# A change to a kernel

A Trainium2 kernel in raw Bass. Each change is traced through the code before it is run; then its result is given, and at the end why.

## The reference

~~~python
import numpy as np
import jax
import jax.numpy as jnp
def _softmax(x, axis=-1):
    return jax.nn.softmax(x, axis=axis)
def _gelu(x):
    return jax.nn.gelu(x, approximate=True)
def _silu(x):
    return jax.nn.silu(x)
def _sigmoid(x):
    return jax.nn.sigmoid(x)
def _layernorm(x, axis=-1, eps=1e-05):
    m = jnp.mean(x, axis=axis, keepdims=True)
    v = jnp.var(x, axis=axis, keepdims=True)
    return (x - m) / jnp.sqrt(v + eps)
def _scatter_add(tgt, idx, src, axis=0):
    return tgt.at[idx].add(src)
def _segment_sum(src, seg, n):
    return jax.ops.segment_sum(src, seg, n)
kernel_name = 'mk_xattn_ffn_d1_seqx_r8_f024b9'
def setup_inputs(seed: int=0):
    np.random.seed(seed)
    _w = jnp.asarray
    def _rec_inputs():
        import jax
        import jax.numpy as jnp
        _rk = jax.random.key(seed)
        x = 7.22e-05 + 1 * jax.random.normal(jax.random.fold_in(_rk, 1), (8, 256, 256), jnp.float32)
        _lenS = 256 - jax.random.randint(jax.random.fold_in(_rk, 7), (8,), 0, max(1, 256 // 4) + 1, jnp.int32)
        _lenS2 = 64 - jax.random.randint(jax.random.fold_in(_rk, 8), (8,), 0, max(1, 64 // 4) + 1, jnp.int32)
        _ctx_512P = jax.random.normal(jax.random.fold_in(_rk, 11), (8, 16, 64), jnp.float32)
        _ctx_512c = jax.random.dirichlet(jax.random.fold_in(_rk, 511), 0.3 * jnp.ones((16,), jnp.float32), (8, 64))
        _ctx_512t = jnp.einsum('bsk,bkd->bsd', _ctx_512c, _ctx_512P)
        _ctx_512t = _ctx_512t * jax.lax.rsqrt(jnp.mean(jnp.square(_ctx_512t)) + 1e-12) * 0.953939
        ctx_512 = -0.000514642 + 1.00011 * (_ctx_512t + 0.3 * jax.random.normal(jax.random.fold_in(_rk, 611), (8, 64, 64), jnp.float32))
        return (x, ctx_512)
    x, ctx_512 = _rec_inputs()
    def _L0_xattn_setup():
        import jax, jax.numpy as jnp
        import numpy as np
        B, S, H, NH, L = (2, 256, 256, 16, 64)
        HD = H // NH
        key = jax.random.key(seed)
        k1, k2, k3, k4, k5 = jax.random.split(key, 5)
        scale = 0.02
        return {'q': jax.random.normal(k1, (B, S, H), dtype=jnp.float32), 'latent_kv': jax.random.normal(k2, (B, S, L), dtype=jnp.float32), 'Wq': jax.random.normal(k3, (H, H), dtype=jnp.float32) * scale, 'Wkv_expand': jax.random.normal(k4, (2 * H, L), dtype=jnp.float32) * scale, 'Wout': jax.random.normal(k5, (H, H), dtype=jnp.float32) * scale}
    _L0_xattn_all = _L0_xattn_setup()
    _L0_xattn_in = {k: v for k, v in _L0_xattn_all.items() if k in ('Wq', 'Wkv_expand', 'Wout')}
    del _L0_xattn_all
    def _L0_ffn_setup():
        import jax, jax.numpy as jnp
        import numpy as np
        EPS = 1e-08
        def _rmsnorm(x, g):
            return g * (x * jax.lax.rsqrt(jnp.mean(x * x, axis=-1, keepdims=True) + EPS))
        def _act_quant(x):
            scale = 127.0 / jnp.clip(jnp.max(jnp.abs(x), axis=-1, keepdims=True), 0.0001, None)
            y = jnp.clip(jnp.round(x * scale), -128, 127) / scale
            return x + jax.lax.stop_gradient(y - x)
        def _ternary_quant(w):
            s = jnp.mean(jnp.abs(w))
            wq = jnp.round(jnp.tanh(w / (s + EPS))) * jnp.arctanh(s)
            return w + jax.lax.stop_gradient(wq - w)
        def _linear_bit(x, w, g):
            xq = _act_quant(_rmsnorm(x, g))
            wq = _ternary_quant(w)
            return jnp.einsum('bsd,od->bso', xq, wq)
        key = jax.random.key(seed)
        k = jax.random.split(key, 4)
        B, S, D, H = (4, 256, 256, 1024)
        std_up = float(np.sqrt(2.0 / (D + H)))
        std_dn = float(np.sqrt(2.0 / (H + D)))
        return {'x': jax.random.normal(k[0], (B, S, D), dtype=jnp.float32), 'w1': jax.random.normal(k[1], (H, D), dtype=jnp.float32) * std_up, 'g1': jnp.ones((D,), dtype=jnp.float32), 'w2': jax.random.normal(k[2], (H, D), dtype=jnp.float32) * std_up, 'g2': jnp.ones((D,), dtype=jnp.float32), 'w3': jax.random.normal(k[3], (D, H), dtype=jnp.float32) * std_dn, 'g3': jnp.ones((H,), dtype=jnp.float32)}
    _L0_ffn_all = _L0_ffn_setup()
    _L0_ffn_in = {k: v for k, v in _L0_ffn_all.items() if k in ('w1', 'g1', 'w2', 'g2', 'w3', 'g3')}
    del _L0_ffn_all
    return {'x': x, 'ctx_512': ctx_512, 'L0_xattn_Wq': _L0_xattn_in['Wq'], 'L0_xattn_Wkv_expand': _L0_xattn_in['Wkv_expand'], 'L0_xattn_Wout': _L0_xattn_in['Wout'], 'L0_ffn_w1': _L0_ffn_in['w1'], 'L0_ffn_g1': _L0_ffn_in['g1'], 'L0_ffn_w2': _L0_ffn_in['w2'], 'L0_ffn_g2': _L0_ffn_in['g2'], 'L0_ffn_w3': _L0_ffn_in['w3'], 'L0_ffn_g3': _L0_ffn_in['g3']}
def reference(x, ctx_512, L0_xattn_Wq, L0_xattn_Wkv_expand, L0_xattn_Wout, L0_ffn_w1, L0_ffn_g1, L0_ffn_w2, L0_ffn_g2, L0_ffn_w3, L0_ffn_g3):
    import jax
    import jax.numpy as jnp
    def _L0_xattn_ref(q, latent_kv, Wq, Wkv_expand, Wout):
        import jax, jax.numpy as jnp
        import numpy as np
        B, S, H, NH, L = (2, 256, 256, 16, 64)
        HD = H // NH
        b, sq, _ = q.shape
        sk = latent_kv.shape[1]
        qp = q @ Wq.T
        kv = latent_kv @ Wkv_expand.T
        k, v = jnp.split(kv, 2, axis=-1)
        qh = qp.reshape(b, sq, NH, HD).transpose(0, 2, 1, 3)
        kh = k.reshape(b, sk, NH, HD).transpose(0, 2, 1, 3)
        vh = v.reshape(b, sk, NH, HD).transpose(0, 2, 1, 3)
        inv_sqrt_d = 1.0 / jnp.sqrt(jnp.float32(HD))
        scores = jnp.einsum('bhqd,bhkd->bhqk', qh, kh) * inv_sqrt_d
        causal = jnp.tril(jnp.ones((sq, sk), dtype=bool))
        scores = jnp.where(causal, scores, jnp.finfo(scores.dtype).min)
        attn = jax.nn.softmax(scores, axis=-1)
        out = jnp.einsum('bhqk,bhkd->bhqd', attn, vh)
        out = out.transpose(0, 2, 1, 3).reshape(b, sq, H)
        return out @ Wout.T
    def _L0_ffn_ref(x, w1, g1, w2, g2, w3, g3):
        import jax, jax.numpy as jnp
        import numpy as np
        EPS = 1e-08
        def _rmsnorm(x, g):
            return g * (x * jax.lax.rsqrt(jnp.mean(x * x, axis=-1, keepdims=True) + EPS))
        def _act_quant(x):
            scale = 127.0 / jnp.clip(jnp.max(jnp.abs(x), axis=-1, keepdims=True), 0.0001, None)
            y = jnp.clip(jnp.round(x * scale), -128, 127) / scale
            return x + jax.lax.stop_gradient(y - x)
        def _ternary_quant(w):
            s = jnp.mean(jnp.abs(w))
            wq = jnp.round(jnp.tanh(w / (s + EPS))) * jnp.arctanh(s)
            return w + jax.lax.stop_gradient(wq - w)
        def _linear_bit(x, w, g):
            xq = _act_quant(_rmsnorm(x, g))
            wq = _ternary_quant(w)
            return jnp.einsum('bsd,od->bso', xq, wq)
        swish = jax.nn.silu(_linear_bit(x, w1, g1))
        x_v = _linear_bit(x, w2, g2)
        h = swish * x_v
        return _linear_bit(h, w3, g3)
    x = x + _L0_xattn_ref(_layernorm(x, axis=-1), ctx_512, L0_xattn_Wq, L0_xattn_Wkv_expand, L0_xattn_Wout)
    x = x + _L0_ffn_ref(_layernorm(x, axis=-1), L0_ffn_w1, L0_ffn_g1, L0_ffn_w2, L0_ffn_g2, L0_ffn_w3, L0_ffn_g3)
    return x
_drawn_inputs = setup_inputs
def setup_inputs(seed=0):
    import zlib
    import numpy as np
    out = dict(_drawn_inputs(seed))
    spreads = {'L0_ffn_g1': (1.0, 0.2), 'L0_ffn_g2': (1.0, 0.2), 'L0_ffn_g3': (1.0, 0.2)}
    factors = {'L0_xattn_Wq': 26.669}
    for name, (base, spread) in spreads.items():
        noise = np.random.default_rng([zlib.crc32(name.encode()), seed]).standard_normal(out[name].shape)
        drawn = base * np.exp(spread * noise) if base else spread * noise
        out[name] = jnp.asarray(drawn.astype(out[name].dtype))
    for name, factor in factors.items():
        out[name] = (out[name] * factor).astype(out[name].dtype)
    return out
~~~

## The kernel

This version passes the check below. Parts that the changes do not touch are left out, as marked.

~~~python
import concourse.bass as bass
from concourse import mybir
from contextlib import ExitStack
fp32 = mybir.dt.float32
bf16 = mybir.dt.bfloat16
i16 = mybir.dt.int16
ALU = mybir.AluOpType
ACT = mybir.ActivationFunctionType
AX = mybir.AxisListType
P = 128
ROUND = 1.5 * 2.0 ** 23
INT_BIAS = 0x4080
MASKED = -3.0e38
CLIP = 1e-4
def need(engine, semaphore, value):
    if isinstance(value, int) and value <= 0:
        return
    engine.wait_ge(semaphore, value)
def build_program(nc, x_d, ctx_d, wq_d, wkv_d, wout_d, w1_d, g1_d, w2_d, g2_d, w3_d, g3_d, out_d):
    B, S, D = x_d.shape
    SK, L = ctx_d.shape[1:]
    H = w1_d.shape[0]
    NH = 16
    HD = D // NH
    TB = S // P
    DC = D // P
# ... lines 27 to 29 left out
    BD = TB * D
    NT = B * TB
# ... lines 32 to 34 left out
    with stack:
        def sb(name, shape, dt=fp32):
            return stack.enter_context(nc.sbuf_tensor(name, shape, dt))
        def bank(name, columns=512):
            return stack.enter_context(nc.psum_tensor(name, [P, columns], fp32))
        def sem(name):
            return stack.enter_context(nc.semaphore(name))
        x_sb = sb("x_sb", [P, NT * D])
        wq_in = sb("wq_in", [P, DC, D])
# ... lines 44 to 55 left out
        wqT = sb("wqT", [P, DC, D])
        woutT = sb("woutT", [P, DC, D])
        wkvT = sb("wkvT", [L, 2 * D])
        ctxT = sb("ctxT", [L, B, 2, SK])
        kT = sb("kT", [P, DC, B * SK])
# ... lines 61 to 75 stand in the diff
        probs = sb("probs", [P, TB, NH * SK])
        half_sum = sb("half_sum", [P, TB, NH, SK // 2])
        row_sum = sb("row_sum", [P, TB, NH])
        recip = sb("recip", [P, TB, NH])
        recip_w = sb("recip_w", [P, TB, D])
# ... lines 81 to 94 left out
        bank4, bank5, bank6, bank7 = bank("bank4"), bank("bank5"), bank("bank6"), bank("bank7")
        halves = (bank6, bank7)
        down_banks, hT_banks = (bank4, bank7), (bank5, bank6)
        x0_in, x12_in, x_in, wq_ld, ctx_ld, wkv_ld, wout_ld, g_ld = map(sem, (
            "x0_in", "x12_in", "x_in", "wq_ld", "ctx_ld", "wkv_ld", "wout_ld", "g_ld"))
        w_ld = [sem(f"w{i}_ld") for i in (1, 2, 3)]
        ones_set, const_set, ident_set, cast_set = map(sem, (
            "ones_set", "const_set", "ident_set", "cast_set"))
        wqT_done, ctxT_done, wkvT_done, kT_done, v_done, woutT_done = map(sem, (
# ... lines 104 to 111 stand in the diff
            "scores_done", "max_ready", "shifted", "probs_ready", "sums_ready", "recip_ready"))
        recip_wide, kp0_ready, half_ready = sem("recip_wide"), sem("kp0_ready"), sem("half_ready")
        pT_done, pT_ready, pv_done, rT_done, rT_ready, attnT_ready = map(sem, (
            "pT_done", "pT_ready", "pv_done", "rT_done", "rT_ready", "attnT_ready"))
        wo_done, bank4_free = sem("wo_done"), sem("bank4_free")
        abs_done, wsum_done, ws_step, inv_ready, ln_in, ln_out, ath_ready = map(sem, (
            "abs_done", "wsum_done", "ws_step", "inv_ready", "ln_in", "ln_out", "ath_ready"))
        tanh_ready, tern_ready, wT_done, wT_ready = map(sem, (
# ... lines 120 to 125 left out
        def live(b):
            return not isinstance(b, int) or b < B
# ... lines 128 to 132 left out
        fb_ve = sb("fb_ve", [P, TB])
# ... lines 134 to 136 left out
        fb_a = sb("fb_a", [P, TB])
# ... lines 138 to 163 left out
        b_bn, b_stats, xc_ready, u_ready, b_ve, b_a, u_max_ready = map(sem, (
            "b_bn", "b_stats", "xc_ready", "u_ready", "b_ve", "b_a", "u_max_ready"))
        um_scaled, mx_ready, m_kept, rmx_ready, qsx_ready, dqx_ready, rootx_ready, boundx_ready = map(sem, (
            "um_scaled", "mx_ready", "m_kept", "rmx_ready", "qsx_ready", "dqx_ready", "rootx_ready", "boundx_ready"))
        qx_ready, xT_done, xqT_ready = map(sem, ("qx_ready", "xT_done", "xqT_ready"))
        up1_done, up2_done, gate_ready, hh_ready, sq_ready, c_ready, cm_ready = map(sem, (
            "up1_done", "up2_done", "gate_ready", "hh_ready", "sq_ready", "c_ready", "cm_ready"))
        bound_ready, w_down_ready, ms_ready, r_ready, mh_ready, rmh_ready, qsh_ready, dqh_ready = map(sem, (
            "bound_ready", "w_down_ready", "ms_ready", "r_ready", "mh_ready", "rmh_ready", "qsh_ready", "dqh_ready"))
        qh_ready, hT_done, hT_ready, down_done, y_ready = map(sem, (
            "qh_ready", "hT_done", "hT_ready", "down_done", "y_ready"))
        stored = (sem("stored_even"), sem("stored_odd"))
        last_c_ready = sem("last_c_ready")
# ... lines 177 to 190 left out
        def tile_cols(b, t, n=D):
            return bass.ds(b * BD + t * D, n)
        with nc.Block() as block:
            @block.sync
            def _(sp):
                def load_x(b0, n):
                    return sp.dma_start(
                        x_sb[:, b0 * BD:(b0 + n) * BD].rearrange("p (n d) -> p n d", d=D),
                        x_d[b0:b0 + n].rearrange("b (t p) d -> p (b t) d", p=P))
                load_x(0, 1).then_inc(x0_in, 16)
                sp.dma_start(ctx_in[:], ctx_d.rearrange("b s l -> (b s) l").rearrange(
# ... lines 202 to 211 stand in the diff
                sp.dma_start(g3b[:], g3_d.partition_broadcast(P)).then_inc(g_ld, 16)
                def store(T, t):
                    need(sp, y_ready, T + 1)
                    sp.dma_start(out_d.rearrange("b s d -> (b s) d")[bass.ds(T * P, P), :],
# ... lines 216 to 219 left out
                for t in range(TB):
                    sp.wait_ge(stored[t], 16 * B)
            @block.gpsimd
            def _(pool):
                g = nc.gpsimd
                g.memset(ident[:], 1.0).then_inc(ones_set, 1)
                g.memset(mask_h[:], 0.0).then_inc(ones_set, 1)
# ... lines 227 to 233 stand in the diff
                g.memset(rms_eps[:], 1e-8)
                g.memset(round_c[:, 0:1], ROUND + INT_BIAS)
                g.memset(round_c[:, 1:2], -float(INT_BIAS))
# ... lines 237 to 242 left out
                g.affine_select(out=head_of[:], in_=head_of[:], compare_op=ALU.is_ge, fill=0.0, base=0,
                                pattern=[[-HD, HPC]], channel_multiplier=1).then_inc(ones_set, 1)
# ... lines 245 to 247 left out
                                base=-SK, pattern=[[0, 1]], channel_multiplier=1)
# ... lines 249 to 264 stand in the diff
                        last = g.tensor_tensor(
                            out=k_diag[:, c, :, :],
                            in0=kT[:, c, bass.ds(b * SK, SK)].unsqueeze(1).to_broadcast([P, HPC, SK]),
                            in1=head_of[:].unsqueeze(2).to_broadcast([P, HPC, SK]), op=ALU.mult)
                    last.then_inc(kp_ready, 1)
                def values(b):
                    need(pool, pv_done, b)
                    v = v_all[:].rearrange("p b d -> p (b d)")[:, bass.ds(b * D, D)]
                    g.tensor_tensor(
                        out=v_pair[:], in0=v.rearrange("p (n h d) -> p n h d", h=2, d=HD),
# ... lines 275 to 288 stand in the diff
                    for t in range(TB):
                        need(pool, probs_ready, 2 * b + t + 1)
                        e = probs[:, t, :].rearrange("p (n h k) -> p n h k", h=2, k=SK // 2)
                        last = g.tensor_tensor(out=half_sum[:, t, :, :], in0=e[:, :, 0, :], in1=e[:, :, 1, :],
                                               op=ALU.add)
                    last.then_inc(half_ready, 1)
                def factor(b):
                    need(pool, b_stats, b + 1)
                    g.tensor_tensor(out=fb_ve[:], in0=fb_mv[:, :, 1], in1=one_eps[:], op=ALU.mult).then_inc(b_ve, 1)
                    need(pool, b_ve, 2 * b + 1)
# ... lines 299 to 305 stand in the diff
                    for t in range(TB):
                        last = g.tensor_tensor(out=u[:, t, :, :],
                                               in0=xc[:, t, :].unsqueeze(1).to_broadcast([P, 2, D]),
                                               in1=g12[:], op=ALU.mult)
                    last.then_inc(u_ready, 1)
                def iteration(j):
                    if from_(j, 2):
# ... lines 313 to 320 stand in the diff
                        values(j + 1)
                        half_sums(j + 1)
                def gained(T, t):
                    need(pool, hh_ready, T + 1)
                    g.tensor_tensor(out=c_h[:, t, :], in0=hh[:, t, :], in1=g3b[:], op=ALU.mult).then_inc(c_ready, 1)
                def scales(T, t, b):
# ... lines 327 to 330 left out
                    if live_tile(T):
                        need(pool, sq_ready, T + 1)
                        g.tensor_tensor(out=ms_h[:, now], in0=sum_sq[:, now], in1=rms_eps[:],
                                        op=ALU.add).then_inc(ms_ready, 1)
# ... lines 335 to 337 left out
                    if live_tile(T):
                        need(pool, ms_ready, T + 1)
                        g.tensor_tensor(out=r_h[:, now], in0=ms_h[:, now], in1=neg_half[:, 0:1],
                                        op=ALU.pow).then_inc(r_ready, 1)
                    if live_tile(T - 1):
                        need(pool, mh_ready, T)
                        need(pool, y_ready, T - 2)
                        g.tensor_tensor(out=dq_h[:, before], in0=m_h[:, before], in1=w_down[:],
                                        op=ALU.mult).then_inc(dqh_ready, 1)
                    if live_tile(T):
                        need(pool, r_ready, T + 1)
                        need(pool, boundx_ready, b + 1)
                        g.tensor_tensor(out=bound_h[:, now], in0=r_h[:, now], in1=bound_x[:, bass.ds(2 * T + 1, 1)],
                                        op=ALU.mult).then_inc(bound_ready, 1)
# ... lines 352 to 373 left out
            def _(pe):
# ... lines 375 to 383 left out
                def values_of(b):
                    for n in range(2):
                        last = nc.tensor.matmul((bank4 if b % 4 == 0 else bank7)[:, n * D:(n + 1) * D], ctxT[:, b + n, :, :],
# ... lines 387 to 397 stand in the diff
                    need(pe, rT_ready, b - 2)
                    for oc in range(DC):
                        for kc in range(DC):
                            last = nc.tensor.matmul(bank5[:, oc * S:(oc + 1) * S], wqT[:, kc, oc * P:(oc + 1) * P],
# ... lines 402 to 468 left out
                def keep_warm(n):
                    for _ in range(n):
# ... lines 471 to 480 stand in the diff
                last.then_inc(ctxT_done, 1)
                pe.wait_ge(wkv_ld, 16)
                for n in range(2 * DC):
                    last = transpose(wide[0:L, n * P:(n + 1) * P], wkv_in[:, n, :])
                last.then_inc(wkvT_done, 1)
                pe.wait_ge(wqT_set, 1)
# ... lines 487 to 498 left out
                scores(0)
# ... lines 500 to 505 stand in the diff
                    return nc.tensor.matmul(bank_[:].bitcast(bf16)[:, n * P:(n + 1) * P], low_half(q), ident_h[:],
# ... lines 507 to 515 left out
                def iteration(j, i=None):
                    first = isinstance(j, int) and j == 0
                    if live(j + 1):
                        scores(j + 1)
# ... lines 520 to 525 stand in the diff
                        need(pe, rT_ready, j)
                        tokens_T(j - 3, bank5)
                    if first:
                        pe.wait_ge(wout_ld, 16)
                        square_T(bank5, wout_in).then_inc(woutT_done, 1)
                    else:
                        project(j - 1)
                    probs_T(j, 1)
                    if first:
                        pe.wait_ge(woutT_set, 1)
                    if from_(j, 3):
                        need(pe, xqT_ready, j - 2)
                    if live(j + 2):
                        query(j + 2)
                    if i is not None:
                        weights_T(i, 0)
                    weigh(j)
                    recip_T(j)
                    if i is not None:
                        weights_T(i, 1)
                    if live(j + 3):
                        normT(j + 3)
                pe.wait_ge(abs_done, 3)
                nc.tensor.matmul(bank6[:, 0:3], ones[:], abs_sum[:], start=True, stop=True).then_inc(wsum_done, 1)
# ... lines 550 to 559 stand in the diff
                    if w == 0:
                        need(pe, xqT_ready, b + 1)
# ... lines 562 to 611 left out
                tokens_T(5, bank7)
                need(pe, bank4_free, B + 1)
                schedule(pe, slot)
# ... lines 615 to 627 stand in the diff
                def query_copy(b):
                    need(act, q_done, b + 1)
                    need(act, scores_done, 2 * b)
                    a.copy(qT[:].rearrange("p c s -> p (c s)"), bank5[:]).then_inc(qT_ready, 1)
# ... lines 632 to 636 left out
                def recip_widen(b):
                    need(act, recip_ready, b + 1)
                    a.copy(recip_w[:].rearrange("p t (n d) -> p (t n) d", d=HD),
                           recip[:].rearrange("p t n -> p (t n)").unsqueeze(2).to_broadcast(
                               [P, TB * NH, HD])).then_inc(recip_wide, 1)
                def recip_T_copy(b):
                    need(act, rT_done, b + 1)
# ... lines 644 to 650 stand in the diff
                def weight_tanh(i):
# ... lines 652 to 665 stand in the diff
                query_copy(1)
# ... lines 667 to 675 stand in the diff
                    need(act, xT_done, b)
                    for t in range(TB):
                        for w in range(2):
                            last = a.activation(q_x[:, t, w, :], u[:, t, w, :], ACT.Identity,
                                                scale=qs_x[:, t, w:w + 1], bias=round_c[:, 0:1])
                        last.then_inc(qx_ready, 1)
                def tokens_T_copy(b, bank_):
                    need(act, xT_done, b + 1)
                    n = TB * 2 * DC * P
                    a.activation(xqT[:].rearrange("p t n k -> p (t n k)")[:, bass.ds(b * n, n)], bank_[:].bitcast(i16),
                                 ACT.Identity, bias=round_c[:, 1:2]).then_inc(xqT_ready, 1)
                def iteration(j, meanwhile=None):
                    if from_(j, 1):
                        recip_T_copy(j - 1)
                    if live(j + 2):
                        norm_T_copy(j + 2)
                    if from_(j, 3):
                        quantise(j - 3)
                    if meanwhile is not None:
                        meanwhile()
                    recip_widen(j)
                    probs_T_copy(j, 0)
                    if isinstance(j, int) and j == 0:
                        act.wait_ge(woutT_done, 1)
                        a.copy(woutT[:].rearrange("p c s -> p (c s)"), bank5[:]).then_inc(woutT_set, 1)
# ... lines 701 to 708 stand in the diff
                    if live(j + 2):
                        query_copy(j + 2)
                    if live(j + 1):
                        exponentials(j + 1, 0)
                        exponentials(j + 1, 1)
# ... lines 714 to 720 left out
                def silu(T, t, b):
                    need(act, up1_done, T + 1)
                    need(act, dqx_ready, b + 1)
                    a.activation(gate[:, t, :], wide[:, 0:H], ACT.Silu,
                                 scale=dq_x[:, bass.ds(2 * T, 1)]).then_inc(gate_ready, 1)
# ... lines 726 to 730 left out
                def hidden_T_copy(T, t):
                    need(act, hT_done, T + 1)
                    a.activation(hT[:, t, :, :].rearrange("p n k -> p (n k)"), hT_banks[t][:].bitcast(i16), ACT.Identity,
                                 bias=round_c[:, 1:2]).then_inc(hT_ready, 1)
# ... lines 735 to 764 left out
                tokens_T_copy(5, bank7)
                schedule(act, slot)
            @block.vector
# ... lines 768 to 781 stand in the diff
                def maximum(b, t):
# ... lines 783 to 785 left out
                def shift(b, t):
                    need(dve, max_ready, 2 * b + t + 1)
                    need(dve, pT_done, 4 * b - 2 + 2 * t if not isinstance(b, int) or b else 0)
                    v.tensor_tensor(probs[:, t, :].rearrange("p (n k) -> p n k", k=SK), by_head(wide, t),
                                    row_max[:, t, :].unsqueeze(2).to_broadcast([P, NH, SK]),
                                    ALU.subtract).then_inc(shifted, 1)
                def sums(b):
                    need(dve, half_ready, b + 1)
                    v.tensor_reduce(out=row_sum[:], in_=half_sum[:], op=ALU.add, axis=AX.X).then_inc(sums_ready, 1)
# ... lines 795 to 797 left out
                def divide(b):
                    need(dve, pv_done, b + 1)
                    need(dve, rT_ready, b + 1)
                    v.tensor_tensor(attnT[:].rearrange("p c s -> p (c s)"), bank4[:],
                                    recipT[:].rearrange("p c s -> p (c s)"), ALU.mult).then_inc(attnT_ready, 1)
                def residual(b):
                    need(dve, wo_done, b + 1)
                    cols = bass.ds(b * BD, BD)
                    v.tensor_tensor(x_sb[:, cols], bank4[:], x_sb[:, cols], ALU.add).then_inc(bank4_free, 1)
                def ternary(i):
                    need(dve, tanh_ready, i + 1)
                    v.tensor_scalar(w_tern[:], w_tanh[:], ROUND, ROUND, ALU.add, ALU.subtract).then_inc(tern_ready, 1)
                def weights_T_copy(i, half):
                    need(dve, wT_done, 2 * i + half + 1)
                    v.tensor_copy(wT[:, (2 * i + half) * (WN // 2):(2 * i + half + 1) * (WN // 2)],
# ... lines 813 to 829 stand in the diff
                dve.wait_ge(kT_set, 2)
                v.tensor_tensor(k_diag[:, 1, :, :], kT[:, 1, 0:SK].unsqueeze(1).to_broadcast([P, HPC, SK]),
                                head_of[:].unsqueeze(2).to_broadcast([P, HPC, SK]), ALU.mult).then_inc(kp0_ready, 1)
                def values_copy(b, n):
                    dve.wait_ge(v_done, n)
                    v.tensor_copy(v_all[:, b:b + 2, :].rearrange("p b d -> p (b d)"),
                                  (bank4 if b % 4 == 0 else bank7)[:]).then_inc(v_set, 1)
# ... lines 837 to 850 stand in the diff
                    steps[0] += 1
                    instruction.then_inc(ws_step, 1)
# ... lines 853 to 862 stand in the diff
                    need(dve, b_bn, 2 * b + 2)
                def aggregate_sum(b):
                    for t in range(TB):
                        last = v.bn_aggr(fb_mv[:, t, :], fb_bn[:, t, :])
# ... lines 867 to 877 left out
                def scales_1(b):
                    need(dve, b_a, b + 1)
                    need(dve, u_max_ready, b + 1)
                    v.tensor_tensor(m_x[:], u_max[:], fb_a[:].unsqueeze(2).to_broadcast([P, TB, 2]),
                                    ALU.mult).then_inc(um_scaled, 1)
# ... lines 883 to 893 left out
                def scales_4(b):
                    need(dve, rmx_ready, b + 1)
                    need(dve, qx_ready, 2 * b)
                    v.scalar_tensor_tensor(out=qs_x[:], in0=rm_x[:], scalar=127.0,
                                           in1=fb_a[:].unsqueeze(2).to_broadcast([P, TB, 2]), op0=ALU.mult,
                                           op1=ALU.mult).then_inc(qsx_ready, 1)
                    if late(b):
                        root_scales(b, 1)
                def product_scales(b, n, m):
                    v.tensor_tensor(dq_x[:, b * 2 * TB:(b + n) * 2 * TB].rearrange("p (t w) -> p t w", w=2), m,
                                    w_ath[:, 0:2].unsqueeze(1).to_broadcast([P, n * TB, 2]),
                                    ALU.mult).then_inc(dqx_ready, n)
# ... lines 906 to 908 left out
                def root_scales(b, n):
                    cols = slice(b * 2 * TB, (b + n) * 2 * TB)
                    need(dve, dqx_ready, b + n)
                    v.tensor_scalar(root_x[:, cols], dq_x[:, cols], float(H) ** -0.5, None,
                                    ALU.mult).then_inc(rootx_ready, n)
                    v.tensor_scalar(bound_x[:, cols], dq_x[:, cols], 127 / CLIP, None,
                                    ALU.mult).then_inc(boundx_ready, n)
                def iteration(j, i=None):
                    front = from_(j, 2)
# ... lines 918 to 930 stand in the diff
                    if from_(j, 1):
                        need(dve, bank4_free, j + 1)
                    shift(j + 1, 0)
                    shift(j + 1, 1)
                    if i is not None:
                        weights_T_copy(i, 0)
                    if isinstance(j, int) and j == B - 2:
                        divide(j)
                    if from_(j, 1):
                        measure_sum(j - 1)
                    if i == 2:
                        weights_T_copy(i, 1)
                    if front:
                        token_max(j - 2)
                        scales_1(j - 2)
                    if from_(j, 1) and not front and i is None:
                        need(dve, b_bn, 2)
                    if from_(j, 1):
                        aggregate_sum(j - 1)
                    if front:
                        scales_2(j - 2)
                    if from_(j, 1):
                        centre(j - 1)
                    if front:
                        scales_3(j - 2)
                    if i is not None and i < 2:
                        weights_T_copy(i, 1)
                    if front:
                        scales_4(j - 2)
                def log_branch():
# ... lines 961 to 965 left out
                    v.tensor_scalar(w_ath[:], w_ath[:], 1.0 / 127, None, ALU.mult).then_inc(ath_ready, 1)
                    dve.wait_ge(ath_ready, 1)
                    v.tensor_scalar(w_down[:], w_ath[:, 2:3], CLIP / 127, None, ALU.mult).then_inc(w_down_ready, 1)
# ... lines 969 to 976 left out
                v.scalar_tensor_tensor(out=w_ln[:], in0=w_s[:], scalar=1.0, in1=one_minus, op0=ALU.add,
                                       op1=ALU.mult).then_inc(ln_in, 1)
# ... lines 979 to 987 left out
                def gated(T, t):
                    need(dve, gate_ready, T + 1)
                    need(dve, up2_done, T + 1)
                    v.tensor_tensor(hh[:, t, :], gate[:, t, :], wide[:, H:2 * H], ALU.mult).then_inc(hh_ready, 1)
                def gained(T, t):
                    need(dve, hh_ready, T + 1)
                    v.tensor_tensor(c_h[:, t, :], hh[:, t, :], g3b[:], ALU.mult).then_inc(last_c_ready, 1)
                def quantise_hidden(T, t):
                    need(dve, qsh_ready, T + 1)
                    need(dve, hT_done, T - 1)
                    v.tensor_scalar(q_h[:, t, :], c_h[:, t, :], qs_h[:, t:t + 1], ROUND + INT_BIAS, ALU.mult,
                                    ALU.add).then_inc(qh_ready, 1)
# ... lines 1000 to 1009 left out
                def hidden_scale(T, t):
# ... lines 1011 to 1013 left out
                    v.tensor_scalar(qs_h[:, one], rm_h[:, one], 127.0, bound_h[:, one], ALU.mult, ALU.min).then_inc(qsh_ready, 1)
# ... lines 1015 to 1089 left out
~~~

## The check

Each version is built for the chip and then run in the instruction-level simulator with its race detector on. The run must end, and the outputs must be finite and agree with the reference within bounds. A version can fail by a data race, a semaphore race, a deadlock, NaN or inf, wrong values, a read of memory that it has not written, or a refusal by the build. The simulator fills memory that was never written with NaN and refuses most reads of bytes that still belong to an earlier tile.

## Change 1, to the kernel above

~~~diff
--- before.py
+++ after.py
@@ -61,15 +61,14 @@
         v_all = sb("v_all", [P, B, D])
         k_diag = sb("k_diag", [P, DC, HPC, SK])
         v_pair = sb("v_pair", [P, 2 * PR, 2, HD])
-        ln_bn = sb("ln_bn", [P, TB, 6])
-        ln_mv = sb("ln_mv", [P, TB, 2])
-        ln_ve = sb("ln_ve", [P, TB])
-        ln_rstd = sb("ln_rstd", [P, TB])
-        ln_nb = sb("ln_nb", [P, TB])
-        neg_half = sb("neg_half", [P, TB])
-        neg_one = sb("neg_one", [P, TB])
-        ln_eps = sb("ln_eps", [P, TB])
-        nrm = sb("nrm", [P, TB, D])
+        wq_bn = sb("wq_bn", [P, DC, 6])
+        wq_mv = sb("wq_mv", [P, DC, 2])
+        ln_bn = sb("ln_bn", [P, NT, 6])
+        ln_mv = sb("ln_mv", [P, NT, 2])
+        ln_ve = sb("ln_ve", [P, NT])
+        ln_rstd = sb("ln_rstd", [P, NT])
+        neg_half = sb("neg_half", [P, NT])
+        ln_eps = sb("ln_eps", [P, NT])
         nT = sb("nT", [P, DC, S])
         qT = sb("qT", [P, DC, S])
         row_max = sb("row_max", [P, TB, NH])
@@ -104,8 +103,9 @@
             "wqT_done", "ctxT_done", "wkvT_done", "kT_done", "v_done", "woutT_done"))
         wqT_set, ctxT_set, wkvT_set, kT_set, v_set, woutT_set = map(sem, (
             "wqT_set", "ctxT_set", "wkvT_set", "kT_set", "v_set", "woutT_set"))
-        bn_done, stats_done, ve_done, rstd_done, nb_done, n_ready = map(sem, (
-            "bn_done", "stats_done", "ve_done", "rstd_done", "nb_done", "n_ready"))
+        wq_bn_done, wq_mean_done, wq_centred = map(sem, ("wq_bn_done", "wq_mean_done", "wq_centred"))
+        bn_done, stats_done, ve_done, rstd_done = map(sem, (
+            "bn_done", "stats_done", "ve_done", "rstd_done"))
         nT_done, nT_ready, q_done, qT_ready, kp_ready, vp_ready = map(sem, (
             "nT_done", "nT_ready", "q_done", "qT_ready", "kp_ready", "vp_ready"))
         scores_done, max_ready, shifted, probs_ready, sums_ready, recip_ready = map(sem, (
@@ -202,10 +202,10 @@
                     "(n p) l -> p n l", p=P)).then_inc(ctx_ld, 16)
                 sp.dma_start(wkv_in[:], wkv_d.rearrange("(n p) l -> p n l", p=P)).then_inc(wkv_ld, 16)
                 load_x(1, 2).then_inc(x12_in, 16)
+                load_x(3, B - 3).then_inc(x_in, 16)
                 for i, w in enumerate((w1_d, w2_d, w3_d)):
                     sp.dma_start(w_in[:, i * WN:(i + 1) * WN].rearrange("p (n c) -> p n c", c=w.shape[1]),
                                  w.rearrange("(n p) c -> p n c", p=P)).then_inc(w_ld[i], 16)
-                load_x(3, B - 3).then_inc(x_in, 16)
                 sp.dma_start(wout_in[:], wout_d.rearrange("(n p) l -> p n l", p=P)).then_inc(wout_ld, 16)
                 sp.dma_start(g12[:, 0, :], g1_d.partition_broadcast(P)).then_inc(g_ld, 16)
                 sp.dma_start(g12[:, 1, :], g2_d.partition_broadcast(P)).then_inc(g_ld, 16)
@@ -227,7 +227,6 @@
                 g.memset(head_of[:], 1.0).then_inc(ones_set, 1)
                 g.memset(key_half[:], 1.0).then_inc(ones_set, 1)
                 g.memset(neg_half[:], -0.5)
-                g.memset(neg_one[:], -1.0)
                 g.memset(ln_eps[:], 1e-5)
                 g.memset(one_eps[:], 1.0 + 1e-8)
                 g.memset(eps_eps[:], 1e-13)
@@ -249,16 +248,14 @@
                 pool.wait_ge(ones_set, 5)
                 g.affine_select(out=head_of[:], in_=head_of[:], compare_op=ALU.is_ge, fill=0.0, base=HD - 1,
                                 pattern=[[HD, HPC]], channel_multiplier=-1).then_inc(const_set, 1)
-                def norm(b):
-                    need(pool, stats_done, b + 1)
-                    g.tensor_tensor(out=ln_ve[:], in0=ln_mv[:, :, 1], in1=ln_eps[:], op=ALU.add).then_inc(ve_done, 1)
-                    need(pool, ve_done, b + 1)
-                    need(pool, n_ready, b)
-                    g.tensor_tensor(out=ln_rstd[:], in0=ln_ve[:], in1=neg_half[:], op=ALU.pow).then_inc(rstd_done, 1)
-                    need(pool, rstd_done, b + 1)
-                    g.tensor_tensor(out=ln_nb[:], in0=ln_mv[:, :, 0], in1=ln_rstd[:], op=ALU.mult).then_inc(nb_done, 1)
-                    need(pool, nb_done, 2 * b + 1)
-                    g.tensor_tensor(out=ln_nb[:], in0=ln_nb[:], in1=neg_one[:], op=ALU.mult).then_inc(nb_done, 1)
+                def row_scales(wave, b, n):
+                    cols = slice(b * TB, (b + n) * TB)
+                    pool.wait_ge(stats_done, b + n)
+                    g.tensor_tensor(out=ln_ve[:, cols], in0=ln_mv[:, cols, 1], in1=ln_eps[:, cols],
+                                    op=ALU.add).then_inc(ve_done, 1)
+                    pool.wait_ge(ve_done, wave)
+                    g.tensor_tensor(out=ln_rstd[:, cols], in0=ln_ve[:, cols], in1=neg_half[:, cols],
+                                    op=ALU.pow).then_inc(rstd_done, 1)
                 def keys(b):
                     need(pool, scores_done, 2 * b)
                     for c in range(1 if isinstance(b, int) and b == 0 else DC):
@@ -275,14 +272,14 @@
                         in1=key_half[:].unsqueeze(1).unsqueeze(3).to_broadcast([P, 2 * PR, 2, HD]),
                         op=ALU.mult).then_inc(vp_ready, 1)
                 pool.wait_ge(const_set, 3)
-                norm(0)
+                row_scales(1, 0, 1)
                 pool.wait_ge(kT_set, 2)
                 keys(0)
+                row_scales(2, 1, 2)
                 pool.wait_ge(v_set, 1)
                 values(0)
-                norm(1)
                 keys(1)
-                norm(2)
+                row_scales(3, 3, B - 3)
                 pool.wait_ge(v_set, 4)
                 def half_sums(b):
                     need(pool, sums_ready, b)
@@ -299,7 +296,7 @@
                     g.tensor_tensor(out=fb_ve[:], in0=fb_ve[:], in1=eps_eps[:], op=ALU.add).then_inc(b_ve, 1)
                     need(pool, b_ve, 2 * b + 2)
                     need(pool, qsx_ready, b)
-                    g.tensor_tensor(out=fb_a[:], in0=fb_ve[:], in1=neg_half[:], op=ALU.pow).then_inc(b_a, 1)
+                    g.tensor_tensor(out=fb_a[:], in0=fb_ve[:], in1=neg_half[:, 0:TB], op=ALU.pow).then_inc(b_a, 1)
                 def scaled(b):
                     need(pool, xc_ready, b + 1)
                     need(pool, qx_ready, 2 * b)
@@ -313,8 +310,6 @@
                         factor(j - 2)
                     if live(j + 2):
                         keys(j + 2)
-                    if live(j + 3):
-                        norm(j + 3)
                     if from_(j, 2):
                         scaled(j - 2)
                     if live(j + 1):
@@ -387,11 +382,10 @@
                                                 wkvT[:, D:2 * D], start=True, stop=True)
                     last.then_inc(v_done, 1)
                 def normT(b):
-                    need(pe, n_ready, b + 1)
                     for kc in range(DC):
                         for t in range(TB):
                             last = transpose(bank6[:, kc * S + t * P:kc * S + (t + 1) * P],
-                                             nrm[:, t, kc * P:(kc + 1) * P])
+                                             x_sb[:, bass.ds(b * BD + t * D + kc * P, P)])
                     last.then_inc(nT_done, 1)
                 def query(b):
                     need(pe, nT_ready, b + 1)
@@ -471,10 +465,11 @@
                         nc.tensor.matmul(wide[:, 1536:1536 + P], ones[:], ones[:], start=True, stop=True)
                 pe.wait_ge(const_set, 1)
                 keep_warm(4)
-                pe.wait_ge(wq_ld, 16)
+                pe.wait_ge(x0_in, 16)
+                normT(0)
+                keep_warm(5)
+                pe.wait_ge(wq_centred, 1)
                 square_T(bank7, wq_in).then_inc(wqT_done, 1)
-                keep_warm(5)
-                normT(0)
                 pe.wait_ge(ctx_ld, 16)
                 for n in range(B * SK // P):
                     last = transpose(bank4[0:L, n * P:(n + 1) * P], ctx_in[:, n, :])
@@ -500,6 +495,7 @@
                 pe.wait_ge(v_set, 2)
                 values_of(4)
                 values_of(6)
+                pe.wait_ge(x12_in, 16)
                 normT(1)
                 query(1)
                 def transposed(bank_, q, n):
@@ -520,6 +516,7 @@
                     if first:
                         pe.wait_ge(inv_ready, 1)
                         normT(2)
+                        pe.wait_ge(x_in, 16)
                         pe.wait_ge(v_set, 4)
                     probs_T(j, 0)
                     if from_(j, 3):
@@ -550,10 +547,8 @@
                 for j in range(3):
                     iteration(j, j)
                 pe.wait_ge(wT_ready, 6)
-                with pe.Fori(3, 5) as j:
+                for j in range(3, 7):
                     iteration(j)
-                iteration(5)
-                iteration(6)
                 def xqT_cols(T, n):
                     return xqT[:].rearrange("p t n k -> p (t n k)")[:, bass.ds((T * 2 * DC + n) * P, P)]
                 def up(T, t, b, w):
@@ -615,13 +610,6 @@
             @block.scalar
             def _(act):
                 a = nc.scalar
-                def normalise(b):
-                    need(act, nb_done, 2 * b + 2)
-                    need(act, nT_done, b)
-                    for t in range(TB):
-                        last = a.activation(nrm[:, t, :], x_sb[:, tile_cols(b, t)], ACT.Identity,
-                                            scale=ln_rstd[:, t:t + 1], bias=ln_nb[:, t:t + 1])
-                    last.then_inc(n_ready, 1)
                 def norm_T_copy(b):
                     need(act, nT_done, b + 1)
                     a.copy(nT[:].rearrange("p c s -> p (c s)"), bank6[:]).then_inc(nT_ready, 1)
@@ -644,7 +632,8 @@
                     a.copy(recipT[:].rearrange("p c s -> p (c s)"), bank5[:]).then_inc(rT_ready, 1)
                 def exponentials(b, t):
                     need(act, shifted, 2 * b + t + 1)
-                    a.activation(probs[:, t, :], probs[:, t, :], ACT.Exp).then_inc(probs_ready, 1)
+                    a.activation(probs[:, t, :], probs[:, t, :], ACT.Exp,
+                                 scale=ln_rstd[:, bass.ds(2 * b + t, 1)]).then_inc(probs_ready, 1)
                 def abs_sums(i):
                     a.activation(wT[:, bass.ds(i * WN, WN)], w_in[:, bass.ds(i * WN, WN)], ACT.Abs,
                                  accum_out=abs_sum[:, bass.ds(i, 1)]).then_inc(abs_done, 1)
@@ -652,14 +641,14 @@
                     a.activation(w_tanh[:], w_in[:, bass.ds(i * WN, WN)], ACT.Tanh,
                                  scale=w_inv[:, bass.ds(i, 1)]).then_inc(tanh_ready, 1)
                 act.dma_start(wq_in[:], wq_d.rearrange("(n p) l -> p n l", p=P)).then_inc(wq_ld, 16)
-                normalise(0)
                 norm_T_copy(0)
+                act.wait_ge(wqT_done, 1)
+                a.copy(wqT[:].rearrange("p c s -> p (c s)"), bank7[:]).then_inc(wqT_set, 1)
                 query_copy(0)
                 act.wait_ge(kT_done, 1)
                 a.copy(kT[:, 1, :], wide[:, 1536:2048]).then_inc(kT_set, 1)
                 for i in range(3):
                     if i == 2:
-                        normalise(1)
                         norm_T_copy(1)
                     act.wait_ge(w_ld[i], 16)
                     abs_sums(i)
@@ -667,9 +656,10 @@
                 for n, bank_ in ((4, bank4), (6, bank7)):
                     act.wait_ge(v_done, n // 2 + 1)
                     a.copy(v_all[:, n:n + 2, :].rearrange("p b d -> p (b d)"), bank_[:]).then_inc(v_set, 1)
+                act.wait_ge(rstd_done, 1)
                 exponentials(0, 0)
                 exponentials(0, 1)
-                normalise(2)
+                act.wait_ge(rstd_done, 3)
                 def quantise(b):
                     need(act, u_ready, b + 1)
                     need(act, qsx_ready, b + 1)
@@ -701,8 +691,6 @@
                     if from_(j, 3):
                         tokens_T_copy(j - 3, bank5)
                     probs_T_copy(j, 1)
-                    if live(j + 3):
-                        normalise(j + 3)
                     if isinstance(j, int) and j == B - 3:
                         act.wait_ge(ln_in, 1)
                         a.activation(w_ln[:], w_ln[:], ACT.Ln).then_inc(ln_out, 1)
@@ -768,14 +756,12 @@
             def _(dve):
                 v = nc.vector
                 def measure(b):
-                    need(dve, stats_done, b)
-                    need(dve, nb_done, 2 * b)
-                    for t in range(TB):
-                        v.bn_stats(ln_bn[:, t, :], x_sb[:, tile_cols(b, t)]).then_inc(bn_done, 1)
+                    for t in range(TB):
+                        v.bn_stats(ln_bn[:, TB * b + t, :], x_sb[:, tile_cols(b, t)]).then_inc(bn_done, 1)
                     need(dve, bn_done, 2 * b + 2)
                 def aggregate(b):
                     for t in range(TB):
-                        last = v.bn_aggr(ln_mv[:, t, :], ln_bn[:, t, :])
+                        last = v.bn_aggr(ln_mv[:, TB * b + t, :], ln_bn[:, TB * b + t, :])
                     last.then_inc(stats_done, 1)
                 def by_head(ap, t):
                     return ap[:].rearrange("p (t n k) -> p t n k", t=TB, k=SK)[:, t, :, :]
@@ -813,17 +799,30 @@
                                   bank7[:].bitcast(bf16)).then_inc(wT_ready, 1)
                 dve.wait_ge(ident_set, 1)
                 v.tensor_copy(ident_h[:], ident[:]).then_inc(cast_set, 1)
+                dve.wait_ge(wq_ld, 16)
+                for c in range(DC):
+                    v.bn_stats(wq_bn[:, c, :], wq_in[:, c, :]).then_inc(wq_bn_done, 1)
+                dve.wait_ge(wq_bn_done, DC)
+                for c in range(DC):
+                    last = v.bn_aggr(wq_mv[:, c, :], wq_bn[:, c, :])
+                last.then_inc(wq_mean_done, 1)
+                dve.wait_ge(wq_mean_done, 1)
+                for c in range(DC):
+                    last = v.tensor_scalar(wq_in[:, c, :], wq_in[:, c, :], wq_mv[:, c, 0:1], float(HD) ** -0.5,
+                                           ALU.subtract, ALU.mult)
+                last.then_inc(wq_centred, 1)
                 dve.wait_ge(x0_in, 16)
                 measure(0)
                 aggregate(0)
-                dve.wait_ge(wqT_done, 1)
-                v.tensor_scalar(wqT[:].rearrange("p c s -> p (c s)"), bank7[:], float(HD) ** -0.5, None,
-                                ALU.mult).then_inc(wqT_set, 1)
                 dve.wait_ge(ctxT_done, 1)
                 v.tensor_copy(ctxT[:], bank4[0:L, :].rearrange("p (b k) -> p b k", k=SK).unsqueeze(2).to_broadcast(
                     [L, B, 2, SK])).then_inc(ctxT_set, 1)
                 dve.wait_ge(wkvT_done, 1)
                 v.tensor_copy(wkvT[:], wide[0:L, 0:512]).then_inc(wkvT_set, 1)
+                dve.wait_ge(x12_in, 16)
+                for b in (1, 2):
+                    measure(b)
+                    aggregate(b)
                 dve.wait_ge(kT_done, 1)
                 v.tensor_copy(kT[:, 0, :], wide[:, 1024:1536]).then_inc(kT_set, 1)
                 dve.wait_ge(const_set, 3)
@@ -837,14 +836,16 @@
                 values_copy(0, 1)
                 values_copy(2, 2)
                 v.memset(w_tmp[:], 0.0).then_inc(bank4_free, 1)
-                dve.wait_ge(x12_in, 16)
-                measure(1)
-                aggregate(1)
+                dve.wait_ge(x_in, 16)
+                measure(3)
+                aggregate(3)
                 maximum(0, 0)
                 maximum(0, 1)
                 shift(0, 0)
                 shift(0, 1)
-                measure(2)
+                for b in range(4, B):
+                    measure(b)
+                    aggregate(b)
                 dve.wait_ge(wsum_done, 1)
                 steps = [0]
                 def step(instruction):
@@ -853,10 +854,8 @@
                     dve.wait_ge(ws_step, steps[0])
                 sq, poly, one_minus, log, diff, small = (w_tmp[:, n, :] for n in range(6))
                 step(v.tensor_scalar(w_s[:], bank6[:, 0:3], 1.0 / (H * D), None, ALU.mult))
-                aggregate(2)
                 step(v.tensor_scalar(w_inv[:], w_s[:], 1e-8, None, ALU.add))
                 v.reciprocal(w_inv[:], w_inv[:]).then_inc(inv_ready, 1)
-                dve.wait_ge(x_in, 16)
                 def measure_sum(b):
                     for t in range(TB):
                         v.bn_stats(fb_bn[:, t, :], x_sb[:, tile_cols(b, t)]).then_inc(b_bn, 1)
@@ -918,13 +917,9 @@
                     sums(j)
                     if from_(j, 1):
                         divide(j - 1)
-                    if live(j + 3):
-                        measure(j + 3)
                     maximum(j + 1, 0)
                     if i is not None:
                         ternary(i)
-                    if live(j + 3):
-                        aggregate(j + 3)
                     if from_(j, 1):
                         residual(j - 1)
                     maximum(j + 1, 1)
~~~

### Trace

**Step 1. Hunks.**
- Buffers: `nrm`, `ln_nb`, `neg_one` go. `wq_bn`, `wq_mv` arrive. `ln_*` and `neg_half` widen from TB=2 to NT=16 columns.
- Semaphores: `nb_done`, `n_ready` go. `wq_bn_done`, `wq_mean_done`, `wq_centred` arrive.
- sync: the x load of batches 3..7 moves ahead of w1..w3.
- gpsimd: `norm(b)` becomes `row_scales` in three waves. `factor` slices `neg_half[:, 0:TB]`.
- tensor: `normT` transposes `x_sb` without `n_ready`. The prologue is reordered. `Fori(3, 5)` plus 5, 6 becomes `range(3, 7)`.
- scalar: `normalise` goes. ACT copies bank7 to `wqT`. Exp gains `scale=ln_rstd`.
- vector: Wq rows are centred and scaled in place. All eight `measure`/`aggregate` calls move to the prologue.

**Step 2. Is the algebra the same?** `wq_in[p, n, l]` holds row n*128+p of Wq, so `bn_stats(wq_bn[:, c, :], wq_in[:, c, :])` averages over the 256 inputs. x·(Wq − row mean) equals (x − mean x)·Wq, so raw x gives the centred query. The 0.25 factor `float(HD) ** -0.5` moves from the `wqT` copy into the same `tensor_scalar`; it is applied once. The remaining factor rstd is per query row. Query rows lie on partitions in `probs[:, t, :]`, so a [P,1] scale fits. rstd is positive, so the row maximum stays the maximum, and exp(rstd·(s − max)) is the wanted numerator.

**Step 3. Does the mask survive scaling?** A masked entry near −3e38 times an rstd above 1.13 passes the fp32 range. A few rows with variance below about 0.78 can do so. The product exists only inside ACTIVATE; the Trainium skill's page on ScalarE gives −Inf→0 for exp after the affine, so `probs` receives 0. Each row has key 0 unmasked, so no row sum is zero.

**Step 4. Centring order.** DVE waits `wq_ld` 16, then two `bn_stats` raise `wq_bn_done` to 2 = DC. The wait for 2 precedes `bn_aggr`, and `wq_mean_done` 1 precedes the pointer-scalar read. The in-place output equals its input address for address, not shifted. PE waits `wq_centred` 1 before `square_T(bank7, wq_in)`. Each same-engine read after write therefore has its semaphore.

**Step 5. `wqT` and bank7.** ACT waits `wqT_done` 1, copies bank7, and raises `wqT_set`. PE still has `pe.wait_ge(wqT_set, 1)` after the wkv transposes, ahead of values and queries. No other engine touches bank7 between.

**Step 6. What else did `n_ready` hold: bank6?** Formerly `normT(b)` waited for an ACT instruction behind `norm_T_copy(b-1)`. Now normT(1) must follow norm_T_copy(0) some other way. `query(b)` has `need(pe, nT_ready, b + 1)`. PE issues query(1) before normT(2), and query(j+2) before normT(j+3); for j=3 that is query(5), waiting for `nT_ready` 6, ahead of normT(6). query(0) stands in unprinted lines, but scores(0) consumes its result before normT(1). The wsum matmul into bank6 follows query(1), and normT(2) follows `inv_ready`, itself after the DVE read of bank6. Closed on bank6 for the query side.

**Step 7. bank6 after probs_T?** `halves = (bank6, bank7)`. normT(j+3) comes after weigh(j), which consumes pT, the product of `probs_T_copy`. The body of weigh is left out; its operand comes from ACT's copies and `pT_ready` exists for it. nT itself: `norm_T_copy(b)` waits `nT_done` b+1, and matmuls complete in program order, so query(b-1) has read nT.

**Step 8. x readiness for PE.** normT(0) follows `x0_in` 16; normT(1), normT(2) follow `x12_in` 16; `x_in` 16 is waited in iteration 0 before normT(3) at its end. `residual(b)` overwrites those columns only after `wo_done`, from later PE work on the same batch. No overlap.

**Step 9. Statistics counts.** `bn_done` gets 2 per batch: waits 2, 4, ..., 16. `stats_done` gets one per batch: Pool waits 1, 3, 8. `ve_done` waits 1, 2, 3. Columns are 0:2, 2:6, 6:16, disjoint, so the dropped reuse waits have nothing to protect. ACT waits `rstd_done` 1 before `exponentials(0, ·)` reads columns 0, 1, and 3 before all others, up to column 15. `neg_half` and `ln_eps` are memset at their full new width on Pool. The Pool pow operands are SBUF fp32 as before.

**Step 10. Can the prologue deadlock?** Wave 3 needs `stats_done` 8, hence DVE past shift(0,1), hence scores(0). scores(0) needs keys(0), which Pool issues after wave 1 only. Wave 2 needs `aggregate(2)`, which waits only on DMA, early PE transposes, Pool's early `ident_set` and DVE's own counts. `keys(1)` needs `scores_done` 2, already from scores(0). ACT waits for wave 3 after both exponentials(0); DVE's later `wsum_done` needs `abs_done` 3, raised earlier by ACT. norm_T_copy(1) needs PE past `v_set` 2, given by DVE before its `x_in` wait. The graph has no cycle.

**Step 11. Orders lost indirectly.** Old `normalise(3)` also placed ACT behind DVE `ternary(0)`, which guards `w_tanh`. Is tanh(1) now free to overwrite it? `exponentials(1, 0)` waits `shifted` 3, and shift(1,0) follows ternary(0) on DVE, so the order remains if tanh(i) runs as iteration i's `meanwhile`, whose caller is left out. `weight_tanh(0)` needs `w_inv`: norm_T_copy(2) waits normT(2), behind `inv_ready`. On DVE, centre(j-1) writes `xc` after token_max(j-2), which reads `u` that scaled(j-2) produced. On Pool, half_sums and values keep `sums_ready` and `pv_done`.

**Step 12. The unrolled PE loop.** `range(3, 7)` gives 3, 4, 5, 6, the same trips. `live(j + 3)` is true for j=3, 4 and false for 5, 6, as the separate calls had. The `nT_ready` and `rT_ready` targets become plain integers.

**Step 13. Weighing.** No fault was found. The riskiest access is `normT(j + 3)` writing bank6 without `n_ready`; `need(pe, nT_ready, b + 1)` in the preceding query closes it, with weigh's consumption of pT for the other use. The residual risk lies in unprinted waits of probs_T, weigh and the tanh callers. The forecast is a pass.

Verdict before the run: it passes the check (chance of passing: 83 in 100).

### Result

The version produced NaN or inf.

~~~text
NonfiniteError: dt.float32@probs_set:[[2048, 128], [1, 1024]]_scaled_and_biased has 768 nonfinite elements, 0.5859375%
~~~

## Trying a fix

The message names `probs`: its view has 128 partitions of step 2048 and 1024 columns. After the affine, 768 of those 131072 elements are nonfinite, which is 0.5859375%. Step 3 foresaw the product but took the final zero as enough; the check also tests the scaled input. `shift` leaves masked entries near `MASKED = -3.0e38`. The added `scale=ln_rstd[:, bass.ds(2 * b + t, 1)]` multiplies them, and an rstd above about 1.134 exceeds the fp32 limit of 3.403e38. The count fits 16 heads times 48 masked keys. A repair must keep the masked product finite and still give zero after Exp. Lowering the constant's magnitude does this for every batch and tile without another instruction. That the left-out mask code takes its fill from `MASKED` is likely.

~~~diff
--- before.py
+++ after.py
@@ -11,5 +11,5 @@
 ROUND = 1.5 * 2.0 ** 23
 INT_BIAS = 0x4080
-MASKED = -3.0e38
+MASKED = -1.0e30
 CLIP = 1e-4
 def need(engine, semaphore, value):
~~~

At -1.0e30 a masked entry leaves fp32 range only for an rstd above 3.4e8, while `ln_eps` of 1e-5 limits rstd to about 316. The product stays hugely negative, so Exp still gives zero. The mask cannot compete with finite scores in the row maximum. No instruction, buffer or semaphore changes. The risks are a left-out use of `MASKED` that needs its old magnitude and a synchronisation fault hidden by the early stop. Chance of passing: 88 in 100.

The patched version passed the check.

The run confirms that a smaller `MASKED` removes the nonfinite scaled input and exposes no second failure; it was not run on a chip. The patch cures the fault: the product itself stays in fp32 range, and no part of the change or overlap is given up. That the mask's fill comes from `MASKED` was a marked guess at left-out lines, which the pass bears out. The printed lines show no second place to mend.

## Why change 1 failed

The rule: a mask constant must stay finite under every scale applied after masking, because this check also tests the value between an activation's affine and its function. Before the change x was normalised before the query and Exp had no scale, so the constant reached the function as it stood.

The Trainium skill's ScalarE page gives −Inf→0 for exp after the affine, measured. On that ground a chip would get the intended 0 (not run); only the checker objects to the intermediate.

The trace in hindsight. Step 3 went wrong at its close. It had the threshold ("above 1.13", "variance below about 0.78") and even expected a few such rows, then closed the matter with "The product exists only inside ACTIVATE" and the chip's −Inf→0. That assumed the simulator does not examine the value between affine and function. The page cited describes the chip's result, while the check lists "NaN or inf" as a failure of its own, beside wrong values.

The printed numbers were enough to expect the overflow: `MASKED`, the scale operand, and 256 roughly unit-normal x values per row. Their sample variance has a standard deviation near 0.09, so 0.777 lies about 2.5 of these below the mean and is expected among the 8 × 63 rows that carry masked keys. Step 13 then left this expected infinity out of its ranking and named bank6 as the riskiest access.

Step 1 also overstates one move: batches 0, 1 and 2 were already measured in the prologue.

To carry over. When a change moves a scale after masking, multiply the mask constant by the largest scale the eps permits; an overflow inside the activation's affine counts as inf for this check, even where the chip's exp turns it into 0.
